# A change to a kernel

A Trainium2 kernel in raw Bass. Each change is traced through the code before it is run; then its result is given, and at the end why.

## The inputs

From the reference program:

~~~python
kernel_name = 'mk_conv_attn_hybrid_d2_conv_nhwc128_r4_d35eea'
~~~

The reference program's inputs, by name, type and shape:

~~~text
x: float32 [16, 32, 32, 32]
L0_conv_bias: float32 [1, 32, 1, 1]
L0_conv_up_filter: float32 [1, 1, 12, 12]
L0_conv_dn_filter: float32 [1, 1, 12, 12]
L1_attn_Wq: float32 [32, 32]
L1_attn_Wk: float32 [32, 32]
L1_attn_Wv: float32 [32, 32]
L1_ffn_gate_w: float32 [16, 32]
L1_ffn_gate_b: float32 [16]
L1_ffn_weight1: float32 [16, 33, 128]
L1_ffn_weight2: float32 [16, 129, 32]
~~~

## The kernel

This version passes the check below. Parts that the changes do not touch are left out, as marked.

~~~python
from contextlib import ExitStack
import numpy as np
import concourse.bass as bass
from concourse import mybir
F32 = mybir.dt.float32
F16 = mybir.dt.float16
BF16 = mybir.dt.bfloat16
ALU = mybir.AluOpType
ACT = mybir.ActivationFunctionType
X = mybir.AxisListType.X
B, H, W, C = 16, 32, 32, 32
S = H * W
P = 128
R = P // C
JW = W // R
BC = H * JW
GB = 4
G = B // GB
KT = S // P
HB = KT // R
TAPS = 12
NS = 7
SPAN = NS + R - 1
AROWS = 2 * NS + 1
TROW = 128
UP_AT, DN_AT = 58, 57
EW = 2 * W + 1
E_ = 16
HID = 128
GE = GB * E_
TOP = 8
PARTS = ((0, B - GB), (B - GB, B))
POOL_LOW = (1, 3)
SLOT = 1024
BANK = 512
NEG = -1.0e30
SLOPE, GAIN = 0.2, float(np.sqrt(2.0))
EPS = 1e-5
PACK = [[8], [7, 1], [6, 2], [5, 3], [4]]
NU = len(PACK)
def packed(u):
    at, out = 0, []
    for n in PACK[u]:
        out.append((n, at))
        at += n * P
    return out
UCOLS = [sum(p) * P for p in PACK]
UOFF = [sum(UCOLS[:u]) for u in range(NU)]
PCOLS = sum(UCOLS)
PLACE = {KT - n: UOFF[u] + at for u in range(NU) for n, at in packed(u)}
C_ID, C_Q, C_QREP, C_MASK, C_AVG, C_BD, C_BDE, C_HALF, C_SUM, C_COLS = 0, 128, 256, 384, 512, 640, 644, 648, 650, 652
def constants():
    q = np.zeros((C, C), np.float64)
    for i in range(C - 1):
        q[:i + 1, i] = 1.0 / np.sqrt((i + 1.0) * (i + 2.0))
        q[i + 1, i] = -(i + 1.0) / np.sqrt((i + 1.0) * (i + 2.0))
    t = np.zeros((P, C_COLS), np.float32)
    t[:, C_ID:C_ID + P] = np.eye(P)
    t[:, C_Q:C_Q + P] = np.kron(np.eye(R), q)
    t[:C, C_QREP:C_QREP + P] = np.tile(q, (1, R))
    t[:, C_MASK:C_MASK + P] = np.triu(np.full((P, P), NEG), 1)
    t[:, C_AVG:C_AVG + P] = np.tile(np.eye(C), (R, R)) / R
    t[:, C_BD:C_BD + GB] = np.kron(np.eye(GB), np.ones((C, 1)))
    t[:GE, C_BDE:C_BDE + GB] = np.kron(np.eye(GB), np.ones((E_, 1)))
    t[:, C_HALF:C_HALF + 2] = np.kron(np.eye(2), np.ones((2 * C, 1)))
    t[C - 1::C, C_SUM:C_SUM + 2] = np.kron(np.eye(2), np.ones((2, 1)))
    return t
def schedule():
    ev = [("xT", 0), ("gn_mean", 0), ("gn_var", 0), ("normalise", 0), ("image", 0), ("UU", 0), ("small", 0), ("xT", 1), ("small", 1), ("xT", 2),
          ("small", 2), ("dnT", 0)]
    for t in range(-4, B + 1):
        def put(n, name, *more):
            if 0 <= n < B:
                ev.append((name, n) + more)
        def group(late, *events):
            if (t - late) % GB == 0 and 0 <= t - late < B:
                ev.extend((e[0], (t - late) // GB) + e[1:] for e in events)
        put(t + 1, "score", 0)
        put(t, "shift")
        put(t + 2, "split_z")
        group(7, ("pool",))
        group(5, ("dev", 1))
        put(t + 4, "up")
        if t == -4:
            ev += [("gn_mean", 1), ("gn_var", 1), ("normalise", 1), ("image", 1)]
        if t == -3:
            ev += [("xT", 3), ("gn_mean", 2), ("gn_var", 2), ("normalise", 2)]
        if t == -2:
            ev += [("gn_mean", 3), ("gn_var", 3), ("normalise", 3)]
        put(t + 4, "leak")
        put(t, "prob", 0)
        group(6, ("logit_exp",), ("route",))
        put(t + 1, "score", 1)
        put(t, "low", 0)
        put(t, "prob", 1)
        put(t, "low", 1)
        group(3, ("proj", 0), ("mean", 0))
        put(t - 1, "pv")
        put(t + 1, "score", 2)
        put(t, "prob", 2)
        put(t, "low", 2)
        group(5, ("uT",))
        put(t + 2, "zK")
        put(t + 3, "down")
        group(3, ("dev", 0))
        put(t + 1, "score", 3)
        put(t, "prob", 3)
        put(t, "low", 3)
        group(5, ("logits",))
        put(t + 2, "yQ")
        group(6, ("wT",))
        put(t + 1, "score", 4)
        put(t + 1, "minus_max")
        put(t, "prob", 4)
        put(t, "low", 4)
        put(t + 2, "zV")
        put(t + 3, "tok")
        put(t + 3, "z_rstd")
        group(5, ("logit_max",))
        group(4, ("proj", 1), ("mean", 1))
        if t in (0, 4):
            ev.append(("image", t // GB + 2))
    last = G - 1
    ev += [("dev", last, 1), ("hidden", 0), ("experts", 0), ("turned", 0), ("scatter", 0), ("uT", last), ("logits", last), ("scatter", 1),
           ("logit_max", last), ("logit_exp", last), ("route", last), ("scatter", 2), ("wT", last), ("pool", last),
           ("hidden", 1), ("experts", 1), ("turned", 1), ("scatter", last)]
    return ev
EVENTS = schedule()
ON_A = ("xT", "small", "dnT", "gn_mean", "gn_var", "proj", "score", "uT", "shift", "down", "wT", "pool", "yQ",
        "experts", "turned", "scatter")
ON_B = ("up", "prob", "logits", "pv", "tok", "zK", "zV", "hidden")
A = {e: n for n, e in enumerate(e for e in EVENTS if e[0] in ON_A)}
BU = {e: n for n, e in enumerate(e for e in EVENTS if e[0] in ON_B)}
LOWS = [(n, i) for n in range(B) for i in range(NU)]
def pool_takes(n, i):
    return i in POOL_LOW and n < B - 1
def hybrid_kernel(nc, x, bias, up_filter, dn_filter, Wq, Wk, Wv, gate_w, gate_b, weight1, weight2, out):
    def by_token(v):
        return v.rearrange("b h w c -> b (h w) c").rearrange("(g b) (a p r) c -> g p b a (r c)", g=G, a=2, r=R)
    x_tokens, out_tokens = by_token(x), by_token(out)
    cst_dram = nc.inline_tensor(constants(), name="shape_constants").ap()
    tables = nc.dram_tensor("filter_tables", (2, AROWS, TROW), F32, kind="Internal").ap()
    with ExitStack() as ctx:
        def sb(name, shape, dt=F32):
            return ctx.enter_context(nc.sbuf_tensor(name, shape, dt))
        def sem(name):
            return ctx.enter_context(nc.semaphore(name))
        cst = sb("cst", [P, C_COLS])
# ... lines 149 to 152 left out
        x_all = sb("x_all", [P, G, SLOT])
        xF_all = sb("xF_all", [P, G, SLOT])
        xin = sb("xin", [P, 2, SLOT])
        biasr = sb("biasr", [P, H])
# ... lines 157 to 161 left out
        gdiff = sb("gdiff", [P, GB])
        pads = sb("pads", [32, 2, TROW])
        dnrow = sb("dnrow", [32, TAPS])
        UU = sb("UU", [P, SPAN, 2, 2 * W])
        D = sb("D", [P, NS, C])
        DD = sb("DD", [P, SPAN, R, C])
        y = sb("y", [P, 2, R, BC])
        positive = sb("positive", [P, SLOT])
# ... lines 170 to 176 left out
        zK = sb("zK", [P, 3, S], F16)
        yQ = sb("yQ", [P, 3, S], F16)
        zV = sb("zV", [P, 3, KT, 2 * C], F16)
# ... lines 180 to 185 left out
        uT = sb("uT", [P, S])
# ... lines 187 to 199 left out
        inverse = sb("inverse", [GE, G])
        diag = sb("diag", [GE, GE])
        wT = sb("wT", [P, KT, GE])
        pooled = sb("pooled", [C + 1, E_, B])
        wq_sb = sb("wq_sb", [C, C])
        wk_sb = sb("wk_sb", [C, C])
        wv_sb = sb("wv_sb", [C, C])
# ... lines 207 to 212 left out
        V2 = sb("V2", [P, 2 * C + 2])
        Bs = sb("Bs", [P, C])
        BB = sb("BB", [P, 4, C], F16)
        ones = sb("ones", [1, B])
        power = sb("power", [P, 1])
        hid = sb("hid", [HID, E_, B])
        o2 = sb("o2", [C, B, E_])
        obd = sb("obd", [GE, G, GB, C])
        early = Pp[:, :, :, :].rearrange("p i j n -> p (i j n)").bitcast(F32)
        def early_part(rows, at, n, a):
            return early[0:rows, at:at + a * n].rearrange("p (a t) -> p a t", a=a)
        upE = early_part(P, 0, EW, AROWS)
        upD = early_part(P, 1024, 2 * W, AROWS)
        dnE = early_part(C, 2048, 2 * W, AROWS)
        U = early[:, 3072:3072 + NS * P].rearrange("p (m q t) -> p m q t", m=NS, q=2)
        yflat = y[:, :, :, :].rearrange("p i t n -> p (i t n)")
        w1_sb = yflat[0:C + 1].rearrange("p (e h) -> p e h", e=E_)
        w2_sb = xin[:, 0, 0:E_ * C].rearrange("p (e c) -> p e c", e=E_)
        w2b_sb = xin[0:1, 1, 0:E_ * C].rearrange("p (e c) -> p e c", e=E_)
        psA = ctx.enter_context(nc.psum_tensor("psA", [P, 2, SLOT], F32))
        psB = ctx.enter_context(nc.psum_tensor("psB", [P, 2, SLOT], F32))
        def slot(e):
            return psA[:, A[e] % 2, :] if e in A else psB[:, BU[e] % 2, :]
        x_loaded = [sem(f"x_loaded{g}") for g in range(G)]
        cst_loaded = sem("cst_loaded")
        proj_loaded = sem("proj_loaded")
        ffn_loaded = sem("ffn_loaded")
        filters_loaded = sem("filters_loaded")
        dn_reversed = sem("dn_reversed")
        tables_stored = sem("tables_stored")
        toeplitz_loaded = sem("toeplitz_loaded")
        dn_toeplitz_loaded = sem("dn_toeplitz_loaded")
        pads_zero = sem("pads_zero")
        fills_ready = sem("fills_ready")
        power_ready = sem("power_ready")
        masks_ready = sem("masks_ready")
        a_filled, a_drained = sem("a_filled"), sem("a_drained")
        b_filled, b_drained = sem("b_filled"), sem("b_drained")
        U_ready = sem("U_ready")
        UU_ready = sem("UU_ready")
        DD_ready = sem("DD_ready")
        stats_ready = sem("stats_ready")
        g_rstd = sem("g_rstd")
        xn_ready = sem("xn_ready")
        xin_ready = sem("xin_ready")
        y_ready = sem("y_ready")
        z_squared = sem("z_squared")
        z_var, z_rstd = sem("z_var"), sem("z_rstd")
# ... lines 261 to 271 left out
        lg_max = sem("lg_max")
        lg_exp = sem("lg_exp")
        route_ready = sem("route_ready")
        stored = sem("stored")
        dve_chain = sem("dve_chain")
        def by_pairs(v, i):
            return v[:, 2 * BC * i:2 * BC * (i + 1)].rearrange("p (b k c) -> p b k c", b=2, k=KT)
        def pair_of_u(i):
            return u[:, :, 2 * C * i:2 * C * (i + 1)].rearrange("p k (b c) -> p b k c", b=2)
        def low_part(queue, engine, n, i):
            N, o = UCOLS[i], UOFF[i]
            queue.wait_ge(b_drained, BU["prob", n, i] + 1)
            return engine.tensor_tensor(Pp[:, n % 2, 1, o:o + N], e32[:, (NU * n + i) % 3, 0:N], Pp[:, n % 2, 0, o:o + N], ALU.subtract)
        def low_count(n, i):
            mine = [m for m in LOWS[:NU * n + i + 1] if pool_takes(*m) == pool_takes(n, i)]
            return (low_by_pool if pool_takes(n, i) else low_by_dve), len(mine)
        block = ctx.enter_context(nc.Block())
        @block.sync
        def _(sp):
            sp.dma_start(x_all[:, 0, :].rearrange("p (b a n) -> p b a n", b=GB, a=2), x_tokens[0]).then_inc(x_loaded[0], 16)
            sp.dma_start(cst[:, :], cst_dram).then_inc(cst_loaded, 16)
            sp.dma_start(wq_sb[:, :], Wq).then_inc(proj_loaded, 16)
            sp.dma_start(wk_sb[:, :], Wk).then_inc(proj_loaded, 16)
            sp.dma_start(wv_sb[:, :], Wv).then_inc(proj_loaded, 16)
            for b in range(GB):
                sp.dma_start(gw_sb[:, b, :], gate_w).then_inc(proj_loaded, 16)
            sp.wait_ge(toeplitz_loaded, 16 * R)
            for g in range(1, G):
                sp.dma_start(x_all[:, g, :].rearrange("p (b a n) -> p b a n", b=GB, a=2), x_tokens[g]).then_inc(x_loaded[g], 16)
            for b in range(GB):
                sp.dma_start(gb_sb[E_ * b:E_ * b + E_, :], gate_b.rearrange("(e a) -> e a", a=1)).then_inc(proj_loaded, 16)
            sp.wait_ge(a_filled, A["down", B - 1] + 1)
            sp.dma_start(w1_sb, weight1.rearrange("e d h -> d e h")).then_inc(ffn_loaded, 16)
            sp.dma_start(w2_sb, weight2[:, 0:HID, :].rearrange("e h o -> h e o")).then_inc(ffn_loaded, 16)
            sp.dma_start(w2b_sb, weight2[:, HID:HID + 1, :].rearrange("e h o -> h e o")).then_inc(ffn_loaded, 16)
            for g in range(G):
                sp.wait_ge(a_drained, A["scatter", g] + 1)
                sp.dma_start(out_tokens[g], x_all[:, g, :].rearrange("p (b a n) -> p b a n", b=GB, a=2)).then_inc(stored, 16)
            sp.wait_ge(stored, 16 * G)
        @block.gpsimd
        def _(pool):
            nc.gpsimd.memset(pads[:, :, :], 0.0).then_inc(pads_zero, 1)
            nc.gpsimd.memset(dnrow[:, :], 0.0).then_inc(pads_zero, 1)
            nc.gpsimd.memset(power[:, :], -0.5).then_inc(power_ready, 1)
            nc.gpsimd.memset(UU[:, :, :, :], 0.0).then_inc(fills_ready, 1)
            nc.gpsimd.memset(DD[:, :, :, :], 0.0).then_inc(fills_ready, 1)
            nc.gpsimd.memset(z32[:, :, :], 1.0).then_inc(fills_ready, 1)
            nc.gpsimd.memset(M4[:, :, :, :], 0.0).then_inc(fills_ready, 1)
            nc.gpsimd.memset(pooled[:, :, :], 1.0).then_inc(fills_ready, 1)
            nc.gpsimd.memset(ones[:, :], 1.0).then_inc(fills_ready, 1)
            pool.wait_ge(power_ready, 1)
            def inverse_root(v, n):
                return nc.gpsimd.tensor_tensor(v, v, power[:, 0:1].broadcast_to([P, n]), ALU.pow)
            def image_input(g):
                pool.wait_ge(xn_ready, g + 1)
                if g == 0:
                    pool.wait_ge(filters_loaded, 48)
                if g >= 2:
                    pool.wait_ge(b_filled, BU["up", GB * (g - 1) - 1] + 1)
                nc.gpsimd.tensor_tensor(xin[:, g % 2, :].rearrange("p (b h j) -> p b h j", b=GB, h=H),
                                        x_all[:, g, :].rearrange("p (b h j) -> p b h j", b=GB, h=H),
                                        biasr[:, :].unsqueeze(1).unsqueeze(3).broadcast_to([P, GB, H, JW]),
                                        ALU.add).then_inc(xin_ready, 1)
            for e in EVENTS:
                name, g = e[0], e[1]
                if name == "gn_var":
                    pool.wait_ge(a_drained, A["gn_var", g] + 1)
                    inverse_root(grstd[:, g, :], GB).then_inc(g_rstd, 1)
                elif name == "image":
                    image_input(g)
                elif name == "leak":
                    v = y[:, g % 2, :, :].rearrange("p t n -> p (t n)")
                    pool.wait_ge(b_drained, BU["up", g] + 1)
                    nc.gpsimd.tensor_tensor(v, v, positive[:, :], ALU.add).then_inc(y_ready, 1)
                elif name == "low" and pool_takes(*e[1:]):
# ... lines 347 to 368 left out
        def _(act):
# ... lines 370 to 379 left out
            for b in range(R):
                act.dma_start(upE[C * b:C * b + C, :, :], up_src).then_inc(toeplitz_loaded, 16)
            act.dma_start(dnE[:, :, :], dn_src).then_inc(dn_toeplitz_loaded, 16)
            for e in EVENTS:
                name, n = e[0], e[1]
                if e in BU:
                    act.wait_ge(b_filled, BU[e] + 1)
                if name == "up":
                    if n >= 2:
                        act.wait_ge(a_filled, A["down", n - 2] + 1)
                    nc.scalar.activation(y[:, n % 2, :, :].rearrange("p t n -> p (t n)"), slot(e), ACT.Copy, scale=SLOPE)
                    if n >= 1:
                        act.wait_ge(y_ready, n)
                    nc.scalar.activation(positive[:, :], slot(e), ACT.Relu, scale=1.0 - SLOPE).then_inc(b_drained, 1)
                elif name == "tok":
                    g, b = n // GB, n % GB
                    nc.scalar.activation(t2_all[:, g, BC * b:BC * b + BC], slot(e)[:, 0:BC], ACT.Copy)
                    if n >= 1:
                        act.wait_ge(z_var, n)
                    nc.scalar.activation(sq_z[:, :], slot(e)[:, BANK:BANK + BC], ACT.Square).then_inc(z_squared, 1)
                    if n >= 1:
                        act.wait_ge(z_split, n)
                    nc.scalar.activation(centred[:, :], slot(e)[:, BANK:BANK + BC], ACT.Copy).then_inc(b_drained, 1)
                elif name == "zK":
                    src = slot(e).bitcast(F16)[:, 0:S].rearrange("p (a r q) -> p a r q", a=2, r=R)
# ... lines 405 to 412 left out
                elif name == "prob":
# ... lines 414 to 416 left out
                    N = UCOLS[e[2]]
# ... lines 418 to 439 left out
        def _(dve):
            chained = [0]
            def link(ins):
                chained[0] += 1
                ins.then_inc(dve_chain, 1)
                dve.wait_ge(dve_chain, chained[0])
            def blocks(n, m, like, first=C_BD):
                return cst[0:like, first:first + n].unsqueeze(2).broadcast_to([like, n, m])
# ... lines 448 to 453 left out
            for e in EVENTS:
# ... lines 455 to 472 left out
                elif name == "gn_var":
                    nc.vector.tensor_scalar(grstd[:, n, :], s[:, 0:GB], EPS, None, ALU.add).then_inc(a_drained, 1)
                elif name == "normalise":
                    dve.wait_ge(g_rstd, n + 1)
                    for b in range(GB):
                        r = slice(BC * b, BC * b + BC)
                        ins = nc.vector.tensor_scalar(x_all[:, n, r], xF_all[:, n, r], gmean[:, n, b:b + 1], grstd[:, n, b:b + 1],
                                                      ALU.subtract, ALU.mult)
                    ins.then_inc(xn_ready, 1)
                elif name == "UU":
                    dve.wait_ge(toeplitz_loaded, 16 * R)
                    link(nc.vector.tensor_tensor(upD, upE[:, :, 0:2 * W], upE[:, :, 1:2 * W + 1], ALU.add))
                    nc.vector.tensor_tensor(U[:, :, 0, :], upD[:, 1:2 * NS:2, :], upD[:, 2:2 * NS + 1:2, :], ALU.add).then_inc(U_ready, 1)
                    nc.vector.tensor_tensor(U[:, :, 1, :], upD[:, 0:2 * NS - 1:2, :], upD[:, 1:2 * NS:2, :], ALU.add).then_inc(U_ready, 1)
                    dve.wait_ge(U_ready, 2)
                    dve.wait_ge(fills_ready, 6)
                    for r in range(R):
                        q = slice(C * r, C * r + C)
                        nc.vector.tensor_copy(UU[q, R - 1 - r:R - 1 - r + NS, :, :], U[q, :, :, :]).then_inc(UU_ready, 1)
                elif name == "small" and n == 0:
                    link(nc.vector.tensor_copy(wvT[:, :], s[0:C, 0:C]))
                    link(nc.vector.tensor_copy(A_sb[:, :], s[0:C, P:P + C]))
                    nc.vector.tensor_tensor(gateT[:, :, :], s[:, BANK:BANK + E_].unsqueeze(1).broadcast_to([P, GB, E_]),
                                            blocks(GB, E_, P), ALU.mult).then_inc(a_drained, 1)
                elif name == "small" and n == 1:
                    link(nc.vector.tensor_copy(T1[:, :, :], s[0:C, 0:C].unsqueeze(1).broadcast_to([C, R, C])))
# ... lines 499 to 530 left out
                elif name == "yQ":
                    dve.wait_ge(y_high, n + 1)
                    v = yQ[2 * C:P, n % 3, :]
                    nc.vector.tensor_tensor(v, s[2 * C:P, :], v, ALU.subtract).then_inc(a_drained, 1)
                elif name == "score":
                    for k, (m, at) in enumerate(packed(e[2])):
                        ins = nc.vector.tensor_reduce(negmax[:, n % 2, m - 1:m], s[:, at:at + P * m], X, ALU.max, negate=True)
                    ins.then_inc(a_drained, 1)
                elif name == "minus_max":
                    dve.wait_ge(a_drained, A["score", n, NU - 1] + 1)
                    v = negmax[:, n % 2, :].unsqueeze(2).broadcast_to([P, KT, 2])
                    link(nc.vector.tensor_copy(M4[:, :, 0:2, C - 1], v))
                    nc.vector.tensor_tensor(M4[:, :, 2:4, C - 1], v, M4[:, :, 0:2, C - 1], ALU.subtract).then_inc(max_ready, 1)
                elif name == "shift":
                    v = yQ[:, n % 3, :]
                    nc.vector.tensor_tensor(v, v, s.bitcast(F16)[:, 0:S], ALU.add).then_inc(a_drained, 1)
                elif name == "low" and not pool_takes(*e[1:]):
                    low_part(dve, nc.vector, n, e[2]).then_inc(low_by_dve, 1)
                elif name == "proj":
                    sv = s.rearrange("p (k d) -> p k d", k=KT)
# ... lines 551 to 571 left out
                elif name == "logit_max":
                    dve.wait_ge(b_drained, BU["logits", n] + 1)
                    link(nc.vector.max(top8[:, :], lg[:, :]))
                    nc.vector.tensor_scalar(ntop[:, :], top8[:, 0:1], -1.0, None, ALU.mult).then_inc(lg_max, 1)
                elif name == "route":
                    link(nc.vector.match_replace(rest[:, :], top8[:, :], lg[:, :], NEG))
                    dve.wait_ge(lg_exp, n + 1)
                    link(nc.vector.reciprocal(inverse[:, n:n + 1], esum[:, :]))
                    nc.vector.tensor_scalar(diag[:, :], ident[0:GE, 0:GE], inverse[:, n:n + 1], None, ALU.mult).then_inc(route_ready, 1)
                    nc.vector.scalar_tensor_tensor(out=xF_all[0:GE, n, :], in0=rest[:, :], scalar=NEG, in1=probs[:, :],
                                                   op0=ALU.is_equal, op1=ALU.mult).then_inc(route_ready, 1)
                elif name == "wT":
                    nc.vector.tensor_copy(wT[:, :, :].rearrange("p k n -> p (k n)"), s[:, 0:KT * GE]).then_inc(a_drained, 1)
                elif name == "pool":
                    for b in range(GB):
                        ins = nc.vector.tensor_copy(pooled[0:C, :, GB * n + b], s[C * b:C * b + C, E_ * b:E_ * b + E_])
                    ins.then_inc(a_drained, 1)
                elif name == "experts":
                    first, last = PARTS[n]
                    nc.vector.tensor_copy(o2[:, first:last, :], s[0:C, E_ * first:E_ * last].rearrange("p (b e) -> p b e", e=E_)).then_inc(a_drained, 1)
                elif name == "turned":
                    groups = range(PARTS[n][0] // GB, PARTS[n][1] // GB)
                    for g in groups:
# ... lines 595 to 602 left out
        def _(pe):
            def by_tile(v):
                w = v.rearrange("p (a q r) -> p a r q", a=2, r=R)
                return lambda k: w[:, k // R, k % R, :]
            def turn(s, src, idn, n=P):
                for k in range(KT):
                    ins = nc.tensor.transpose(s[:, n * k:n * k + n], src(k), idn)
                return ins
            def within(v, shift):
                return v.rearrange("p (h j) -> p h j", j=JW)[:, :, max(0, shift):JW + min(0, shift)]
            def convolve(out_cols, matrices):
                for i, (m, v, shift) in enumerate(sorted(matrices, key=lambda a: a[2] != 0)):
                    ins = nc.tensor.matmul(within(out_cols, -shift), m, within(v, shift), start=i == 0, stop=i == len(matrices) - 1)
                return ins
            def image_cols(n, k):
                at = BC * (n % GB) + P * k
                return tF[:, at:at + P]
            def pieces(first, last):
                cuts = [first] + [c for c in (BANK,) if first < c < last] + [last]
                return list(zip(cuts, cuts[1:]))
            pe.wait_ge(cst_loaded, 16)
            for e in EVENTS:
# ... lines 625 to 658 left out
                elif name == "up":
                    if n % GB == 0:
                        pe.wait_ge(xin_ready, n // GB + 1)
                    if n == 0:
                        pe.wait_ge(UU_ready, R)
                    img = xin[:, n // GB % 2, BC * (n % GB):BC * (n % GB) + BC]
                    for t in range(R):
                        ins = convolve(s[:, BC * t:BC * t + BC],
                                       [(UU[:, R * k - t + NS - 1, :, :], img, k) for k in (-1, 0, 1) if 0 <= R * k - t + NS - 1 < SPAN])
                elif name == "down":
                    pe.wait_ge(y_ready, n + 1)
                    if n == 0:
                        pe.wait_ge(a_drained, A["dnT", 0] + 1)
                    ins = convolve(s[:, 0:BC], [(DD[:, R * k + t + 3, :, :], y[:, n % 2, t, :], k) for k in (-1, 0, 1)
                                                for t in range(R) if 0 <= R * k + t + 3 < SPAN])
                elif name == "tok":
                    pe.wait_ge(a_drained, A["down", n] + 1)
                    for k in range(HB):
                        nc.tensor.transpose(s[:, P * k:P * k + P], image_cols(n, k), ident)
# ... lines 678 to 716 left out
                elif name == "pv":
# ... lines 718 to 720 left out
                    for i in range(2):
                        last = R * (i + 1) - 1
                        for j in range(last + 1):
                            q = max(P * j, BANK * i)
                            N = BANK * (i + 1) - q
# ... lines 726 to 746 left out
                elif name == "pool":
                    pe.wait_ge(a_drained, A["wT", n] + 1)
                    for k in range(KT):
                        ins = nc.tensor.matmul(s[:, 0:GE], u[:, k, :], wT[:, k, :], start=k == 0, stop=k == KT - 1)
                elif name == "hidden":
                    first, last = PARTS[n]
                    if n == 0:
                        pe.wait_ge(ffn_loaded, 48)
                    pe.wait_ge(a_drained, A["pool", last // GB - 1] + 1)
                    for x_ in range(E_):
                        ins = nc.tensor.matmul(s[:, B * x_ + first:B * x_ + last], w1_sb[:, x_, :], pooled[:, x_, first:last], start=True, stop=True)
                elif name == "experts":
                    first, last = PARTS[n]
                    pe.wait_ge(b_drained, BU["hidden", n] + 1)
                    sv = s[0:C, 0:B * E_].rearrange("p (b e) -> p e b", b=B)[:, :, first:last]
                    for x_ in range(E_):
                        nc.tensor.matmul(sv[:, x_, :], w2_sb[:, x_, :], hid[:, x_, first:last], start=True, stop=False)
                        ins = nc.tensor.matmul(sv[:, x_, :], w2b_sb[:, x_, :], ones[:, first:last], start=False, stop=True)
                elif name == "turned":
                    pe.wait_ge(a_drained, A["experts", n] + 1)
                    for g in range(PARTS[n][0] // GB, PARTS[n][1] // GB):
                        ins = nc.tensor.transpose(s[0:GE, C * g:C * g + C], o2[:, GB * g:GB * g + GB, :], ident[0:C, 0:C])
                elif name == "scatter":
                    pe.wait_ge(a_drained, A["turned", n // (G - 1)] + 1)
                    tile = by_tile(xF_all[0:GE, n, :])
                    for k in range(KT):
# ... lines 773 to 776 left out
_INS = ['x', 'L0_conv_bias', 'L0_conv_up_filter', 'L0_conv_dn_filter', 'L1_attn_Wq', 'L1_attn_Wk', 'L1_attn_Wv',
        'L1_ffn_gate_w', 'L1_ffn_gate_b', 'L1_ffn_weight1', 'L1_ffn_weight2']
_OUTS = [((16, 32, 32, 32), 'float32')]
def kernel(**inputs):
# ... lines 781 to 786 left out
    for name in _INS:
        a = _np.ascontiguousarray(inputs[name])
        arrays[f"in_{name}_dram"] = a
        args.append(nc.dram_tensor(f"in_{name}_dram", a.shape, _mybir.dt.from_np(a.dtype), kind="ExternalInput").ap())
    for i, (shape, dtype) in enumerate(_OUTS):
        dt = _mybir.dt.from_np(_np.dtype(dtype))
        args.append(nc.dram_tensor(f"out_{i}_dram", shape, dt, kind="ExternalOutput").ap())
# ... lines 794 to 797 left out
~~~

## The check

Each version is built for the chip and then run in the instruction-level simulator with its race detector on. The run must end, and the outputs must be finite and agree with the reference within bounds. A version can fail by a data race, a semaphore race, a deadlock, NaN or inf, wrong values, a read of memory that it has not written, or a refusal by the build. The simulator fills memory that was never written with NaN and refuses most reads of bytes that still belong to an earlier tile.

## Change 1, to the kernel above

~~~diff
--- before.py
+++ after.py
@@ -30,12 +30,13 @@
 GE = GB * E_
 TOP = 8
 PARTS = ((0, B - GB), (B - GB, B))
-POOL_LOW = (1, 3)
+POOL_LOW = (0, 1, 4)
 SLOT = 1024
 BANK = 512
 NEG = -1.0e30
 SLOPE, GAIN = 0.2, float(np.sqrt(2.0))
 EPS = 1e-5
+UP_SCALE = 64.0
 PACK = [[8], [7, 1], [6, 2], [5, 3], [4]]
 NU = len(PACK)
 def packed(u):
@@ -48,7 +49,7 @@
 UOFF = [sum(UCOLS[:u]) for u in range(NU)]
 PCOLS = sum(UCOLS)
 PLACE = {KT - n: UOFF[u] + at for u in range(NU) for n, at in packed(u)}
-C_ID, C_Q, C_QREP, C_MASK, C_AVG, C_BD, C_BDE, C_HALF, C_SUM, C_COLS = 0, 128, 256, 384, 512, 640, 644, 648, 650, 652
+C_ID, C_Q, C_QREP, C_MASK, C_AVG, C_BD, C_BDE, C_HALF, C_SUM, C_ROW, C_COLS = 0, 128, 256, 384, 512, 640, 644, 648, 650, 652, 653
 def constants():
     q = np.zeros((C, C), np.float64)
     for i in range(C - 1):
@@ -64,66 +65,75 @@
     t[:GE, C_BDE:C_BDE + GB] = np.kron(np.eye(GB), np.ones((E_, 1)))
     t[:, C_HALF:C_HALF + 2] = np.kron(np.eye(2), np.ones((2 * C, 1)))
     t[C - 1::C, C_SUM:C_SUM + 2] = np.kron(np.eye(2), np.ones((2, 1)))
+    t[3 * C + 1, C_ROW] = -1.0
     return t
+LAST = [("dev", G - 1, 1), ("hidden", 0), ("experts", 0), ("uT", G - 1), ("turned", 0), ("scatter", 0), ("logits", G - 1), ("scatter", 1),
+        ("logit_max", G - 1), ("logit_exp", G - 1), ("route", G - 1), ("scatter", 2), ("wT", G - 1), ("pool", G - 1),
+        ("hidden", 1), ("experts", 1), ("turned", 1), ("scatter", G - 1)]
 def schedule():
-    ev = [("xT", 0), ("gn_mean", 0), ("gn_var", 0), ("normalise", 0), ("image", 0), ("UU", 0), ("small", 0), ("xT", 1), ("small", 1), ("xT", 2),
-          ("small", 2), ("dnT", 0)]
-    for t in range(-4, B + 1):
+    ev = [("xT", 0), ("gn_mean", 0), ("gn_var", 0), ("U", 0), ("normalise", 0), ("image", 0), ("UU", 0), ("image_low", 0)]
+    for t in range(-6, B + 6):
         def put(n, name, *more):
             if 0 <= n < B:
                 ev.append((name, n) + more)
-        def group(late, *events):
-            if (t - late) % GB == 0 and 0 <= t - late < B:
-                ev.extend((e[0], (t - late) // GB) + e[1:] for e in events)
+        def group(late, name, *more):
+            if (t - late) % GB == 0 and 0 <= t - late < B and (name, (t - late) // GB) + more not in LAST:
+                ev.append((name, (t - late) // GB) + more)
+        put(t + 4, "up")
+        put(t + 2, "split_z")
+        put(t, "prob", 0)
+        put(t + 3, "down")
+        group(6, "logit_exp")
+        put(t + 4, "leak")
+        put(t, "zV")
+        group(6, "route")
         put(t + 1, "score", 0)
-        put(t, "shift")
-        put(t + 2, "split_z")
-        group(7, ("pool",))
-        group(5, ("dev", 1))
-        put(t + 4, "up")
+        group(5, "dev", 1)
+        put(t, "low", 0)
+        put(t, "prob", 1)
+        put(t + 1, "score", 3)
+        put(t - 1, "pv")
+        group(4, "mean", 0)
+        put(t, "low", 1)
+        put(t + 1, "score", 4)
+        put(t + 1, "score", 2)
+        group(4, "dev", 0)
+        put(t + 2, "zK")
+        put(t, "prob", 2)
+        group(5, "uT")
+        put(t + 1, "score", 1)
+        if t == -5:
+            ev += [("small", 0), ("xT", 1), ("small", 1), ("xT", 2), ("small", 2), ("dnT", 0)]
         if t == -4:
             ev += [("gn_mean", 1), ("gn_var", 1), ("normalise", 1), ("image", 1)]
         if t == -3:
-            ev += [("xT", 3), ("gn_mean", 2), ("gn_var", 2), ("normalise", 2)]
+            ev += [("xT", 3), ("gn_mean", 2), ("gn_var", 2), ("normalise", 2), ("image_low", 1)]
         if t == -2:
             ev += [("gn_mean", 3), ("gn_var", 3), ("normalise", 3)]
-        put(t + 4, "leak")
-        put(t, "prob", 0)
-        group(6, ("logit_exp",), ("route",))
-        put(t + 1, "score", 1)
-        put(t, "low", 0)
-        put(t, "prob", 1)
-        put(t, "low", 1)
-        group(3, ("proj", 0), ("mean", 0))
-        put(t - 1, "pv")
-        put(t + 1, "score", 2)
-        put(t, "prob", 2)
-        put(t, "low", 2)
-        group(5, ("uT",))
-        put(t + 2, "zK")
-        put(t + 3, "down")
-        group(3, ("dev", 0))
-        put(t + 1, "score", 3)
-        put(t, "prob", 3)
-        put(t, "low", 3)
-        group(5, ("logits",))
-        put(t + 2, "yQ")
-        group(6, ("wT",))
-        put(t + 1, "score", 4)
+        if t in (0, GB):
+            ev.append(("image", t // GB + 2))
+        if t in (1, GB + 1):
+            ev.append(("image_low", t // GB + 2))
+        if t >= B - 2:
+            put(t - (B - 2), "w1")
         put(t + 1, "minus_max")
         put(t, "prob", 4)
+        put(t, "low", 2)
+        group(7, "pool")
+        group(6, "wT")
+        group(5, "logits")
+        group(4, "proj", 1)
+        put(t + 3, "tok")
+        group(3, "proj", 0)
+        put(t, "prob", 3)
+        group(4, "mean", 1)
         put(t, "low", 4)
-        put(t + 2, "zV")
-        put(t + 3, "tok")
         put(t + 3, "z_rstd")
-        group(5, ("logit_max",))
-        group(4, ("proj", 1), ("mean", 1))
-        if t in (0, 4):
-            ev.append(("image", t // GB + 2))
-    last = G - 1
-    ev += [("dev", last, 1), ("hidden", 0), ("experts", 0), ("turned", 0), ("scatter", 0), ("uT", last), ("logits", last), ("scatter", 1),
-           ("logit_max", last), ("logit_exp", last), ("route", last), ("scatter", 2), ("wT", last), ("pool", last),
-           ("hidden", 1), ("experts", 1), ("turned", 1), ("scatter", last)]
+        put(t + 1, "shift")
+        put(t, "low", 3)
+        group(5, "logit_max")
+        put(t + 2, "yQ")
+    ev += LAST
     return ev
 EVENTS = schedule()
 ON_A = ("xT", "small", "dnT", "gn_mean", "gn_var", "proj", "score", "uT", "shift", "down", "wT", "pool", "yQ",
@@ -162,7 +172,7 @@
         gdiff = sb("gdiff", [P, GB])
         pads = sb("pads", [32, 2, TROW])
         dnrow = sb("dnrow", [32, TAPS])
-        UU = sb("UU", [P, SPAN, 2, 2 * W])
+        UU = sb("UU", [P, 2, SPAN, 2, 2 * W], F16)
         D = sb("D", [P, NS, C])
         DD = sb("DD", [P, SPAN, R, C])
         y = sb("y", [P, 2, R, BC])
@@ -200,7 +210,8 @@
         inverse = sb("inverse", [GE, G])
         diag = sb("diag", [GE, GE])
         wT = sb("wT", [P, KT, GE])
-        pooled = sb("pooled", [C + 1, E_, B])
+        pooled32 = sb("pooled32", [C, E_, GB])
+        pooled = sb("pooled", [3 * C + 2, E_, B], F16)
         wq_sb = sb("wq_sb", [C, C])
         wk_sb = sb("wk_sb", [C, C])
         wv_sb = sb("wv_sb", [C, C])
@@ -213,7 +224,7 @@
         V2 = sb("V2", [P, 2 * C + 2])
         Bs = sb("Bs", [P, C])
         BB = sb("BB", [P, 4, C], F16)
-        ones = sb("ones", [1, B])
+        w2bias = sb("w2bias", [C, E_])
         power = sb("power", [P, 1])
         hid = sb("hid", [HID, E_, B])
         o2 = sb("o2", [C, B, E_])
@@ -225,10 +236,12 @@
         upD = early_part(P, 1024, 2 * W, AROWS)
         dnE = early_part(C, 2048, 2 * W, AROWS)
         U = early[:, 3072:3072 + NS * P].rearrange("p (m q t) -> p m q t", m=NS, q=2)
+        U_parts = early[:, 4096:4096 + NS * P].bitcast(F16).rearrange("p (i m q t) -> p i m q t", i=2, m=NS, q=2)
+        img = [[xin[:, i, :].bitcast(F16)[:, SLOT * j:SLOT * j + SLOT] for j in range(2)] for i in range(2)]
         yflat = y[:, :, :, :].rearrange("p i t n -> p (i t n)")
-        w1_sb = yflat[0:C + 1].rearrange("p (e h) -> p e h", e=E_)
+        w1_sb = yflat[0:3 * C + 2].rearrange("p (e h) -> p e h", e=E_)
+        w1_parts = positive[:, :].bitcast(F16)[0:3 * C + 2].rearrange("p (e h) -> p e h", e=E_)
         w2_sb = xin[:, 0, 0:E_ * C].rearrange("p (e c) -> p e c", e=E_)
-        w2b_sb = xin[0:1, 1, 0:E_ * C].rearrange("p (e c) -> p e c", e=E_)
         psA = ctx.enter_context(nc.psum_tensor("psA", [P, 2, SLOT], F32))
         psB = ctx.enter_context(nc.psum_tensor("psB", [P, 2, SLOT], F32))
         def slot(e):
@@ -237,6 +250,8 @@
         cst_loaded = sem("cst_loaded")
         proj_loaded = sem("proj_loaded")
         ffn_loaded = sem("ffn_loaded")
+        w2bias_loaded = sem("w2bias_loaded")
+        w1_high, w1_split = sem("w1_high"), sem("w1_split")
         filters_loaded = sem("filters_loaded")
         dn_reversed = sem("dn_reversed")
         tables_stored = sem("tables_stored")
@@ -254,7 +269,9 @@
         stats_ready = sem("stats_ready")
         g_rstd = sem("g_rstd")
         xn_ready = sem("xn_ready")
-        xin_ready = sem("xin_ready")
+        xin_sum, xin_high, xin_ready = sem("xin_sum"), sem("xin_high"), sem("xin_ready")
+        U_split = sem("U_split")
+        UU_low = sem("UU_low")
         y_ready = sem("y_ready")
         z_squared = sem("z_squared")
         z_var, z_rstd = sem("z_var"), sem("z_rstd")
@@ -272,6 +289,7 @@
         lg_max = sem("lg_max")
         lg_exp = sem("lg_exp")
         route_ready = sem("route_ready")
+        pooled_split = sem("pooled_split")
         stored = sem("stored")
         dve_chain = sem("dve_chain")
         def by_pairs(v, i):
@@ -298,12 +316,16 @@
             sp.wait_ge(toeplitz_loaded, 16 * R)
             for g in range(1, G):
                 sp.dma_start(x_all[:, g, :].rearrange("p (b a n) -> p b a n", b=GB, a=2), x_tokens[g]).then_inc(x_loaded[g], 16)
+            with nc.allow_non_contiguous_dma(reason="a small transposed bias"):
+                sp.dma_start(w2bias[:, :], weight2[:, HID, :].rearrange("e o -> o e")).then_inc(w2bias_loaded, 16)
             for b in range(GB):
                 sp.dma_start(gb_sb[E_ * b:E_ * b + E_, :], gate_b.rearrange("(e a) -> e a", a=1)).then_inc(proj_loaded, 16)
             sp.wait_ge(a_filled, A["down", B - 1] + 1)
-            sp.dma_start(w1_sb, weight1.rearrange("e d h -> d e h")).then_inc(ffn_loaded, 16)
+            for i in range(3):
+                sp.dma_start(w1_sb[C * i:C * i + C], weight1[:, 0:C, :].rearrange("e d h -> d e h")).then_inc(ffn_loaded, 16)
+            for i in range(2):
+                sp.dma_start(w1_sb[3 * C + i:3 * C + i + 1], weight1[:, C:C + 1, :].rearrange("e d h -> d e h")).then_inc(ffn_loaded, 16)
             sp.dma_start(w2_sb, weight2[:, 0:HID, :].rearrange("e h o -> h e o")).then_inc(ffn_loaded, 16)
-            sp.dma_start(w2b_sb, weight2[:, HID:HID + 1, :].rearrange("e h o -> h e o")).then_inc(ffn_loaded, 16)
             for g in range(G):
                 sp.wait_ge(a_drained, A["scatter", g] + 1)
                 sp.dma_start(out_tokens[g], x_all[:, g, :].rearrange("p (b a n) -> p b a n", b=GB, a=2)).then_inc(stored, 16)
@@ -313,12 +335,11 @@
             nc.gpsimd.memset(pads[:, :, :], 0.0).then_inc(pads_zero, 1)
             nc.gpsimd.memset(dnrow[:, :], 0.0).then_inc(pads_zero, 1)
             nc.gpsimd.memset(power[:, :], -0.5).then_inc(power_ready, 1)
-            nc.gpsimd.memset(UU[:, :, :, :], 0.0).then_inc(fills_ready, 1)
+            nc.gpsimd.memset(UU[:, :, :, :, :], 0.0).then_inc(fills_ready, 1)
             nc.gpsimd.memset(DD[:, :, :, :], 0.0).then_inc(fills_ready, 1)
             nc.gpsimd.memset(z32[:, :, :], 1.0).then_inc(fills_ready, 1)
             nc.gpsimd.memset(M4[:, :, :, :], 0.0).then_inc(fills_ready, 1)
             nc.gpsimd.memset(pooled[:, :, :], 1.0).then_inc(fills_ready, 1)
-            nc.gpsimd.memset(ones[:, :], 1.0).then_inc(fills_ready, 1)
             pool.wait_ge(power_ready, 1)
             def inverse_root(v, n):
                 return nc.gpsimd.tensor_tensor(v, v, power[:, 0:1].broadcast_to([P, n]), ALU.pow)
@@ -326,12 +347,8 @@
                 pool.wait_ge(xn_ready, g + 1)
                 if g == 0:
                     pool.wait_ge(filters_loaded, 48)
-                if g >= 2:
-                    pool.wait_ge(b_filled, BU["up", GB * (g - 1) - 1] + 1)
-                nc.gpsimd.tensor_tensor(xin[:, g % 2, :].rearrange("p (b h j) -> p b h j", b=GB, h=H),
-                                        x_all[:, g, :].rearrange("p (b h j) -> p b h j", b=GB, h=H),
-                                        biasr[:, :].unsqueeze(1).unsqueeze(3).broadcast_to([P, GB, H, JW]),
-                                        ALU.add).then_inc(xin_ready, 1)
+                v = x_all[:, g, :].rearrange("p (b h j) -> p b h j", b=GB, h=H)
+                nc.gpsimd.tensor_tensor(v, v, biasr[:, :].unsqueeze(1).unsqueeze(3).broadcast_to([P, GB, H, JW]), ALU.add).then_inc(xin_sum, 1)
             for e in EVENTS:
                 name, g = e[0], e[1]
                 if name == "gn_var":
@@ -384,13 +401,24 @@
                 name, n = e[0], e[1]
                 if e in BU:
                     act.wait_ge(b_filled, BU[e] + 1)
+                if name == "image":
+                    act.wait_ge(xin_sum, n + 1)
+                    if n >= 2:
+                        act.wait_ge(b_filled, BU["up", GB * (n - 1) - 1] + 1)
+                    nc.scalar.activation(img[n % 2][0], x_all[:, n, :], ACT.Copy).then_inc(xin_high, 1)
+                if name == "UU":
+                    act.wait_ge(U_split, 2)
+                    act.wait_ge(fills_ready, 6)
+                    for r in range(R):
+                        q = slice(C * r, C * r + C)
+                        nc.scalar.activation(UU[q, 1, R - 1 - r:R - 1 - r + NS, :, :], U_parts[q, 1, :, :, :], ACT.Copy).then_inc(UU_low, 1)
                 if name == "up":
                     if n >= 2:
                         act.wait_ge(a_filled, A["down", n - 2] + 1)
-                    nc.scalar.activation(y[:, n % 2, :, :].rearrange("p t n -> p (t n)"), slot(e), ACT.Copy, scale=SLOPE)
+                    nc.scalar.activation(y[:, n % 2, :, :].rearrange("p t n -> p (t n)"), slot(e), ACT.Copy, scale=SLOPE / UP_SCALE)
                     if n >= 1:
                         act.wait_ge(y_ready, n)
-                    nc.scalar.activation(positive[:, :], slot(e), ACT.Relu, scale=1.0 - SLOPE).then_inc(b_drained, 1)
+                    nc.scalar.activation(positive[:, :], slot(e), ACT.Relu, scale=(1.0 - SLOPE) / UP_SCALE).then_inc(b_drained, 1)
                 elif name == "tok":
                     g, b = n // GB, n % GB
                     nc.scalar.activation(t2_all[:, g, BC * b:BC * b + BC], slot(e)[:, 0:BC], ACT.Copy)
@@ -479,16 +507,24 @@
                         ins = nc.vector.tensor_scalar(x_all[:, n, r], xF_all[:, n, r], gmean[:, n, b:b + 1], grstd[:, n, b:b + 1],
                                                       ALU.subtract, ALU.mult)
                     ins.then_inc(xn_ready, 1)
-                elif name == "UU":
+                elif name == "U":
                     dve.wait_ge(toeplitz_loaded, 16 * R)
                     link(nc.vector.tensor_tensor(upD, upE[:, :, 0:2 * W], upE[:, :, 1:2 * W + 1], ALU.add))
                     nc.vector.tensor_tensor(U[:, :, 0, :], upD[:, 1:2 * NS:2, :], upD[:, 2:2 * NS + 1:2, :], ALU.add).then_inc(U_ready, 1)
                     nc.vector.tensor_tensor(U[:, :, 1, :], upD[:, 0:2 * NS - 1:2, :], upD[:, 1:2 * NS:2, :], ALU.add).then_inc(U_ready, 1)
                     dve.wait_ge(U_ready, 2)
+                    high, low = U_parts[:, 0, :, :, :], U_parts[:, 1, :, :, :]
+                    nc.vector.tensor_scalar(high, U, UP_SCALE, None, ALU.mult).then_inc(U_split, 1)
+                    dve.wait_ge(U_split, 1)
+                    nc.vector.scalar_tensor_tensor(out=low, in0=U, scalar=UP_SCALE, in1=high, op0=ALU.mult, op1=ALU.subtract).then_inc(U_split, 1)
+                elif name == "UU":
                     dve.wait_ge(fills_ready, 6)
                     for r in range(R):
                         q = slice(C * r, C * r + C)
-                        nc.vector.tensor_copy(UU[q, R - 1 - r:R - 1 - r + NS, :, :], U[q, :, :, :]).then_inc(UU_ready, 1)
+                        nc.vector.tensor_copy(UU[q, 0, R - 1 - r:R - 1 - r + NS, :, :], U_parts[q, 0, :, :, :]).then_inc(UU_ready, 1)
+                elif name == "image_low":
+                    dve.wait_ge(xin_high, n + 1)
+                    nc.vector.tensor_tensor(img[n % 2][1], x_all[:, n, :], img[n % 2][0], ALU.subtract).then_inc(xin_ready, 1)
                 elif name == "small" and n == 0:
                     link(nc.vector.tensor_copy(wvT[:, :], s[0:C, 0:C]))
                     link(nc.vector.tensor_copy(A_sb[:, :], s[0:C, P:P + C]))
@@ -537,7 +573,7 @@
                         ins = nc.vector.tensor_reduce(negmax[:, n % 2, m - 1:m], s[:, at:at + P * m], X, ALU.max, negate=True)
                     ins.then_inc(a_drained, 1)
                 elif name == "minus_max":
-                    dve.wait_ge(a_drained, A["score", n, NU - 1] + 1)
+                    dve.wait_ge(a_drained, max(A["score", n, i] for i in range(NU)) + 1)
                     v = negmax[:, n % 2, :].unsqueeze(2).broadcast_to([P, KT, 2])
                     link(nc.vector.tensor_copy(M4[:, :, 0:2, C - 1], v))
                     nc.vector.tensor_tensor(M4[:, :, 2:4, C - 1], v, M4[:, :, 0:2, C - 1], ALU.subtract).then_inc(max_ready, 1)
@@ -580,15 +616,35 @@
                     nc.vector.tensor_scalar(diag[:, :], ident[0:GE, 0:GE], inverse[:, n:n + 1], None, ALU.mult).then_inc(route_ready, 1)
                     nc.vector.scalar_tensor_tensor(out=xF_all[0:GE, n, :], in0=rest[:, :], scalar=NEG, in1=probs[:, :],
                                                    op0=ALU.is_equal, op1=ALU.mult).then_inc(route_ready, 1)
+                elif name == "w1":
+                    if n == 0:
+                        dve.wait_ge(ffn_loaded, 16 * 6)
+                        nc.vector.tensor_copy(w1_parts, w1_sb).then_inc(w1_high, 1)
+                    elif n == 1:
+                        dve.wait_ge(w1_high, 1)
+                        v = w1_parts[2 * C:3 * C]
+                        nc.vector.tensor_tensor(v, w1_sb[2 * C:3 * C], v, ALU.subtract).then_inc(w1_split, 1)
+                    else:
+                        v = w1_parts[3 * C:3 * C + 2]
+                        nc.vector.scalar_tensor_tensor(out=v, in0=v, scalar=cst[3 * C:3 * C + 2, C_ROW:C_ROW + 1], in1=w1_sb[3 * C:3 * C + 2],
+                                                       op0=ALU.mult, op1=ALU.add).then_inc(w1_split, 1)
                 elif name == "wT":
                     nc.vector.tensor_copy(wT[:, :, :].rearrange("p k n -> p (k n)"), s[:, 0:KT * GE]).then_inc(a_drained, 1)
                 elif name == "pool":
                     for b in range(GB):
-                        ins = nc.vector.tensor_copy(pooled[0:C, :, GB * n + b], s[C * b:C * b + C, E_ * b:E_ * b + E_])
+                        ins = nc.vector.tensor_copy(pooled32[:, :, b], s[C * b:C * b + C, E_ * b:E_ * b + E_])
                     ins.then_inc(a_drained, 1)
+                    dve.wait_ge(a_drained, A["pool", n] + 1)
+                    v = pooled[:, :, GB * n:GB * n + GB]
+                    link(nc.vector.tensor_copy(v[0:C], pooled32[:, :, :]))
+                    nc.vector.tensor_copy(v[2 * C:3 * C], pooled32[:, :, :]).then_inc(pooled_split, 1)
+                    nc.vector.tensor_tensor(v[C:2 * C], pooled32[:, :, :], v[0:C], ALU.subtract).then_inc(pooled_split, 1)
                 elif name == "experts":
                     first, last = PARTS[n]
-                    nc.vector.tensor_copy(o2[:, first:last, :], s[0:C, E_ * first:E_ * last].rearrange("p (b e) -> p b e", e=E_)).then_inc(a_drained, 1)
+                    if n == 0:
+                        dve.wait_ge(w2bias_loaded, 16)
+                    nc.vector.tensor_tensor(o2[:, first:last, :], s[0:C, E_ * first:E_ * last].rearrange("p (b e) -> p b e", e=E_),
+                                            w2bias[:, :].unsqueeze(1).broadcast_to([C, last - first, E_]), ALU.add).then_inc(a_drained, 1)
                 elif name == "turned":
                     groups = range(PARTS[n][0] // GB, PARTS[n][1] // GB)
                     for g in groups:
@@ -661,10 +717,12 @@
                         pe.wait_ge(xin_ready, n // GB + 1)
                     if n == 0:
                         pe.wait_ge(UU_ready, R)
-                    img = xin[:, n // GB % 2, BC * (n % GB):BC * (n % GB) + BC]
+                        pe.wait_ge(UU_low, R)
+                    parts = [v[:, BC * (n % GB):BC * (n % GB) + BC] for v in img[n // GB % 2]]
                     for t in range(R):
                         ins = convolve(s[:, BC * t:BC * t + BC],
-                                       [(UU[:, R * k - t + NS - 1, :, :], img, k) for k in (-1, 0, 1) if 0 <= R * k - t + NS - 1 < SPAN])
+                                       [(UU[:, i, R * k - t + NS - 1, :, :], parts[j], k) for k in (-1, 0, 1) if 0 <= R * k - t + NS - 1 < SPAN
+                                        for i, j in ((0, 0), (0, 1), (1, 0))])
                 elif name == "down":
                     pe.wait_ge(y_ready, n + 1)
                     if n == 0:
@@ -751,17 +809,16 @@
                 elif name == "hidden":
                     first, last = PARTS[n]
                     if n == 0:
-                        pe.wait_ge(ffn_loaded, 48)
-                    pe.wait_ge(a_drained, A["pool", last // GB - 1] + 1)
+                        pe.wait_ge(w1_split, 2)
+                    pe.wait_ge(pooled_split, 2 * (last // GB))
                     for x_ in range(E_):
-                        ins = nc.tensor.matmul(s[:, B * x_ + first:B * x_ + last], w1_sb[:, x_, :], pooled[:, x_, first:last], start=True, stop=True)
+                        ins = nc.tensor.matmul(s[:, B * x_ + first:B * x_ + last], w1_parts[:, x_, :], pooled[:, x_, first:last], start=True, stop=True)
                 elif name == "experts":
                     first, last = PARTS[n]
                     pe.wait_ge(b_drained, BU["hidden", n] + 1)
                     sv = s[0:C, 0:B * E_].rearrange("p (b e) -> p e b", b=B)[:, :, first:last]
                     for x_ in range(E_):
-                        nc.tensor.matmul(sv[:, x_, :], w2_sb[:, x_, :], hid[:, x_, first:last], start=True, stop=False)
-                        ins = nc.tensor.matmul(sv[:, x_, :], w2b_sb[:, x_, :], ones[:, first:last], start=False, stop=True)
+                        ins = nc.tensor.matmul(sv[:, x_, :], w2_sb[:, x_, :], hid[:, x_, first:last], start=True, stop=True)
                 elif name == "turned":
                     pe.wait_ge(a_drained, A["experts", n] + 1)
                     for g in range(PARTS[n][0] // GB, PARTS[n][1] // GB):
~~~

### Trace

1. Hunks in the diff's order.
- `POOL_LOW` becomes `(0, 1, 4)`; `UP_SCALE = 64.0`; a constant column `C_ROW` is added, with `t[97, C_ROW] = -1`.
- `schedule()` is rewritten: t runs from -6 to 21, new events `U`, `image_low` and `w1` appear, and the tail moves into `LAST`.
- `UU` becomes F16 with a high/low axis. `pooled` becomes F16 on 98 partitions; `pooled32` and `w2bias` are new; `ones` goes.
- `U_parts`, `img` and `w1_parts` are F16 views of `early`, `xin` and `positive`; `w2b_sb` goes.
- New semaphores: `w2bias_loaded`, `w1_high`, `w1_split`, `xin_sum`, `xin_high`, `U_split`, `UU_low`, `pooled_split`.
- SP: a w2bias load, and five w1 loads plus one w2 load on `ffn_loaded`.
- Pool: the memset of `ones` is removed; the image add now works in place in `x_all`.
- ACT: image high part, low half of `UU`, scaled `up`.
- DVE: `U`, `UU`, `image_low`, `minus_max`, `w1`, `pool`, `experts`.
- PE: three-term `up`, `hidden` on `w1_parts`, `experts` without a bias matmul.

2. `U_parts` space. `PCOLS` is 36 * 128 = 4608, and `Pp` in F16 has 2*2*4608 elements, which is 9216 floats. `U` covers 3072 to 3968 and `U_parts` covers 4096 to 4992. Both fit and do not overlap. `dnE` covers 2048 to 3008. Closed by the sums.

3. `U` on DVE. `dve.wait_ge(U_ready, 2)` precedes the high part; `dve.wait_ge(U_split, 1)` precedes the low part, which reads `high`. ACT waits `U_split, 2` before reading part 1. DVE's `UU` reads part 0, whose completion was awaited at `U_split, 1`. The producers are ordered.

4. Fills. Does every wait on `fills_ready` still have enough increments? Pool's memsets that carry `.then_inc(fills_ready, 1)` were `UU`, `DD`, `z32`, `M4`, `pooled` and `ones`: six, matching the passing `dve.wait_ge(fills_ready, 6)`. The diff deletes `nc.gpsimd.memset(ones[:, :], 1.0).then_inc(fills_ready, 1)` and adds no memset. The hunk header, 12 lines to 11, agrees. The count now stops at 5.

5. Waits on that semaphore in the new code: DVE's `UU` keeps `dve.wait_ge(fills_ready, 6)`, and ACT's `UU` adds `act.wait_ge(fills_ready, 6)`. Could a left-out line supply the sixth increment? Some lines are omitted, but the changes do not touch them. Had one incremented this semaphore, the passing code would have made seven against a wait of 6, letting one fill finish unguarded. The printed six match the constant exactly, so the printed lines give a total of 5.

6. Following it forward. The events begin `xT 0, gn_mean 0, gn_var 0, U 0, normalise 0, image 0, UU 0, image_low 0`. DVE gets through `normalise 0` and `U`, then stands at `fills_ready >= 6` with the value 5. ACT does image 0 (`xin_high` = 1), then stands at the same wait. `UU_ready` and `UU_low` stay 0, and `xin_ready` stays 0 because `image_low` lies behind `UU` on DVE. PE's `up 0` waits for `xin_ready >= 1`, so it never starts. Nothing else printed raises the value. The Trainium skill's page on debugging hangs names unsatisfiable semaphore waits as a usual kernel-level cause; this is one.

7. Image path. Pool adds the bias into `x_all` after `xn_ready`, ACT casts after `xin_sum`, and DVE subtracts after `xin_high`. For g >= 2, ACT waits for `up` of `GB * (g - 1) - 1` before overwriting `img[g % 2][0]`. `img[..][1]` is written by DVE after that ACT instruction, so it inherits the order. Closed by `xin_high, n + 1`.

8. `w1` events. `if t >= B - 2: put(t - (B - 2), "w1")` with t up to 21 gives n = 0 to 7, not 0 to 2. n = 0 copies, n = 1 subtracts, and n = 2 to 7 all take the `else` branch. On row 97 the scalar is -1, so each trip computes v = w1 - v: n = 2 gives the low part, n = 3 roughly the high part, and n = 7 the high part again. Six trips leave a doubled bias with the high part of row 96. `w1_split` reaches 7 while `hidden` waits for 2, and the in-place trips n = 3 to 7 have no wait between them. The Trainium skill's VectorE page says the drain does not make a same-engine read-after-write safe. This is a second fault, but it lies at t = 16 and later, far behind step 6.

9. `ffn_loaded`: three loads of 32 rows, two of one row, and w2 make 6 * 16 = 96, which `16 * 6` matches. `w1_parts` aliases `positive`, whose last reader is `leak` 15. The first load waits for `down` 15, which itself waits `y_ready` 16, so `leak` is over. Closed.

10. `pooled`: DVE waits `A["pool", n] + 1` on `a_drained` before reading `pooled32`, and `link` orders v[0:C] before the subtraction. `hidden` waits 2 * 3 = 6, then 8. The rows 96 and 97 keep Pool's 1.0. The next group's `pooled32` writes follow the reads by a whole trip; the printed lines show no direct wait, a minor doubt.

11. Operand rules. The matmul pairs are F16 with F16 in `up` and `hidden`; output stays fp32 in PSUM. The partition starts 32, 64 and 96 are quadrant starts, and paired SBUF inputs start together. `experts` reads one PSUM tensor and one SBUF tensor. Nothing here suggests a refusal.

12. Weighing. The missing sixth fill stops DVE and ACT on every schedule before the first `up` matmul, so it is met first. The extra `w1` trips would matter only later. The forecast is a hang at `fills_ready >= 6`.

Verdict before the run: it deadlocks (chance of passing: 3 in 100).

### Result

The version deadlocked.

~~~text
DeadlockException: Deadlock detected!
simulate(): machine quiescent with 41 timeline(s) still parked — deadlock:
  core 0 I-103: parked on SemWait { wait: SyncWait { sync_type: semaphore, id: 122, ant_name: Some("b_drained"), wait_mode: sem_ge_imm, wait_value: Some(1), wait_reg: None }, receive_overhead_ns: 35 }
  core 0 I-1095: parked on SemWait { wait: SyncWait { sync_type: semaphore, id: 116, ant_name: Some("fills_ready"), wait_mode: sem_ge_imm, wait_value: Some(6), wait_reg: None }, receive_overhead_ns: 7 }
[cut]
~~~

## Trying a fix

Steps 4 to 6 found it: I-1095 is parked on `fills_ready` at 6, which five memsets cannot reach; I-103 waits for `b_drained` 1 behind it. Both printed waits must ask for 5. Step 8's surplus `w1` trips, a separate later fault, are bounded too. The message is cut.

~~~diff
--- before.py
+++ after.py
@@ -115,5 +115,5 @@
         if t in (1, GB + 1):
             ev.append(("image_low", t // GB + 2))
-        if t >= B - 2:
+        if B - 2 <= t <= B:
             put(t - (B - 2), "w1")
         put(t + 1, "minus_max")
@@ -409,5 +409,5 @@
                 if name == "UU":
                     act.wait_ge(U_split, 2)
-                    act.wait_ge(fills_ready, 6)
+                    act.wait_ge(fills_ready, 5)
                     for r in range(R):
                         q = slice(C * r, C * r + C)
@@ -519,5 +519,5 @@
                     nc.vector.scalar_tensor_tensor(out=low, in0=U, scalar=UP_SCALE, in1=high, op0=ALU.mult, op1=ALU.subtract).then_inc(U_split, 1)
                 elif name == "UU":
-                    dve.wait_ge(fills_ready, 6)
+                    dve.wait_ge(fills_ready, 5)
                     for r in range(R):
                         q = slice(C * r, C * r + C)
~~~

Five memsets now meet both waits of 5, and all remaining fills are still covered, so `UU`, `image_low` and `up` can proceed. The bound on t leaves `w1` trips 0, 1 and 2, so `w1_split` ends at the awaited 2 and the low bias row stays. The risk is a left-out wait for 6 on `fills_ready`, or a left-out wait that depends on the old order of `score`, `prob` and `low`. A pass is more likely than not. Chance of passing: 73 in 100.

The patched version passed the check.

The run ends and passes, so five fills suffice for the printed waits and no left-out wait for 6 blocked it. The patch cures the deadlock and gives up no fill, overlap or part of the change; it was not run on a chip. No run tested the `w1` bound alone, so by the code it ends the extra trips, but the run does not prove that hunk. The forecast's risk from left-out waits was a guess and was not met.

## Why change 1 failed

A wait for more than the sum of all increments is never met; the rule comes from the code and the message. Before the change, the memset of `ones` supplied the sixth increment. With 5, all remaining fills, `UU` included, are still awaited. The same count would hang a chip too: the Trainium skill's page on debugging hangs lists unsatisfiable semaphore waits as a cause of hangs.

The trace in hindsight. Steps 4 to 6 decided it. Step 10 undercounts in "by a whole trip": `pool` events stand four or more trips apart, at t = 7, 11 and 15, with the last in `LAST`; its doubt about `pooled32` concerns a direct wait, and the passing run reported no race there. Step 2 rests on the left-out declaration of `Pp`. The second fault, step 8, recounts correctly: n = 0 to 7, `w1_split` up to 7. Its place is one off: n = 2 at t = 16 is the wanted low part, and the extra trips begin with n = 3 at t = 17. The patched version does not have them, because `B - 2 <= t <= B` gives n = 0, 1, 2. The failing run stopped before reaching them.

To carry over. When a change deletes an instruction that carries a semaphore increment, recount the increments and compare the sum with every wait on that semaphore, old and new.
